# A change to a kernel

A Trainium2 kernel in Tile for eight cores. Each change is traced through the code before it is run; then its result is given, and at the end why.

## The inputs

From the reference program:

~~~python
kernel_name = 'mk_decoder_preln_d1_seqx_r4_babcd8'
~~~

The reference program's inputs, by name, type and shape, before any split over the cores:

~~~text
x: bfloat16 [2, 1024, 256]
ctx_768: bfloat16 [2, 77, 192]
L0_attn_Wq: bfloat16 [256, 256]
L0_attn_Wk: bfloat16 [256, 256]
L0_attn_Wv: bfloat16 [256, 256]
L0_attn_Wo: bfloat16 [256, 256]
L0_attn_pek: bfloat16 [513, 16]
L0_attn_pev: bfloat16 [513, 16]
L0_xattn_Wq: bfloat16 [256, 1024]
L0_xattn_Wk: bfloat16 [192, 1024]
L0_xattn_Wv: bfloat16 [192, 1024]
L0_xattn_Wo: bfloat16 [1024, 256]
L0_xattn_bo: bfloat16 [256]
L0_ffn_wg: bfloat16 [256, 8]
L0_ffn_W: bfloat16 [8, 256, 256]
L0_ffn_b: bfloat16 [8, 256]
~~~

## The kernel

This version passes the check below. Parts that the changes do not touch are left out, as marked.

~~~python
import contextlib
import concourse.bass as bass
import concourse.tile as tile
from concourse import mybir
from concourse.bass import AP
BF = mybir.dt.bfloat16
F32 = mybir.dt.float32
U32 = mybir.dt.uint32
ALU = mybir.AluOpType
ACTF = mybir.ActivationFunctionType
AX = mybir.AxisListType
NEG = -1.0e30
def input_shard_spec():
    return {
        "x": ("core_a", None, None),
        "ctx_768": ("core_a", None, None),
    }
def sap(t, off, dims):
    return AP(t.tensor, t.offset + off, [list(t.ap[0])] + [list(d) for d in dims])
def raw(t):
    return t.tensor if hasattr(t, "tensor") else t
def kernel(tc, ins, outs):
# ... lines 23 to 26 left out
    D = 256
    groups = [list(range(8))]
    with contextlib.ExitStack() as es:
        cst = es.enter_context(tc.tile_pool(name="cst", bufs=1))
        wrk = es.enter_context(tc.tile_pool(name="wrk", bufs=2))
        drm = es.enter_context(tc.tile_pool(name="drm", bufs=1, space=bass.MemoryType.DRAM))
        psA = es.enter_context(tc.tile_pool(name="psA", bufs=1, space=bass.MemoryType.PSUM))
        rot = {"S": 0, "T": 0, "D": 0, "L": 0}
        held = set()
        def turn(k, n):
            v = rot[k]
            while k == "S" and v in held:
                v = (v + 1) % n
            rot[k] = (v + 1) % n
            return v
        def bank(b, dt=F32):
            return psA.tile([128, 512 if dt is F32 else 1024], dt, tag="b%d%s" % (b, "f" if dt is F32 else "h"),
                            name="bk%d" % b, offset=2048 * b)
        def two(s):
            return psA.tile([128, 1024], F32, tag="two%d" % s, name="two%d" % s, offset=4096 * s)
        def ps2():
            return two(turn("S", 3))
        def pair(hold=False):
            s = turn("S", 3)
            if hold:
                held.add(s)
            return bank(2 * s), bank(2 * s + 1)
        def pst():
            return bank(6 + turn("T", 2), BF)
        def pst32():
            return bank(6 + turn("T", 2))
        def pd():
            return two(turn("D", 2))
        spare = [4, 5, 6, 7]
        def pl32():
            return bank(spare[turn("L", len(spare))])
        def plb():
            return bank(spare[turn("L", len(spare))], BF)
        ET = mybir.EngineType
# ... lines 66 to 68 left out
        att_cm = tc.tile_pool(name="att", bufs=1)
        att = att_cm.__enter__()
        jj_v = nc.vector.snap(nc.vector.partition_id() % 4)
        jj_a = nc.scalar.snap(nc.scalar.partition_id() % 4)
        def load(name, shp, src, eng=None):
            t = cst.tile(shp, BF, name=name)
            return t, (eng or nc.sync).dma_start(out=t[:], in_=src)
        pek = ins["L0_attn_pek"]
        pev = ins["L0_attn_pev"]
        x_own = cst.tile([128, 2, D], BF, name="x_own")
        def load_own(a, eng, jj):
            eng.dma_start(out=x_own[:, a, :], in_=AP(raw(x), (jj * 16 + 512 * a) * D, [[64 * D, 8], [D, 16], [1, D]]))
# ... lines 81 to 83 left out
        x_all = cst.tile([128, 8, D], BF, name="x_all")
        xflat = x[0, :, :]
        def load_x(hf):
            nc.sync.dma_start(out=x_all[:, 4 * hf:4 * hf + 4, :],
                              in_=xflat[512 * hf:512 * hf + 512, :].rearrange("(t p) d -> p t d", p=128))
        load_x(0)
        load_x(1)
        PK = drm.tile([400, 16], BF, name="PK")
        nc.sync.dma_start(out=PK[0:63, :], in_=AP(raw(pek), 0, [[0, 63], [1, 16]]))
        nc.sync.dma_start(out=PK[63:391, :], in_=pek[0:328, :])
        wqT = cst.tile([128, 2, D], BF, name="wqT")
        nc.sync.dma_start_transpose(out=wqT[:], in_=ins["L0_attn_Wq"][:, :])
        wkT = cst.tile([128, 2, D], BF, name="wkT")
        nc.sync.dma_start_transpose(out=wkT[:], in_=ins["L0_attn_Wk"][:, :])
        T2 = cst.tile([128, 384], BF, name="T2")
        nc.sync.dma_start_transpose(out=sap(T2, 0, [[384, 1], [1, 384]]), in_=AP(PK.tensor, PK.offset, [[16, 384], [1, 128]]))
        pev_n, _ = load("pev_n", [128, 2, 16], pev[1:257, :].rearrange("(a p) d -> p a d", p=128))
        pev0b, _ = load("pev0b", [128, 16], AP(raw(pev), 0, [[0, 128], [1, 16]]))
        pev0h, _ = load("pev0h", [128, 1], AP(raw(pev), 0, [[0, 8], [1, 16], [1, 1]]))
        def sel(out, base, pattern, mult, op, fill=0.0):
            nc.gpsimd.affine_select(out=out, in_=out, compare_op=op, fill=fill, base=base, pattern=pattern,
                                    channel_multiplier=mult)
        Qbd = att.tile([128, 2, 16, 16, 8], BF, name="Qbd")
        Qrl = att.tile([128, 2, 2, 16, 8, 8], BF, name="Qrl")
        def mm2(out, lhsT, rhs, start, stop=True):
            for z in range(2):
                nc.tensor.matmul(out=out[64 * z:64 * z + 64], lhsT=lhsT[:, 64 * z:64 * z + 64], rhs=rhs, start=start,
                                 stop=stop, skip_group_check=True)
        def tr2(out, in_):
            for z in range(2):
                nc.tensor.transpose(out=out[64 * z:64 * z + 64], in_=in_[:, 64 * z:64 * z + 64], identity=ident[:])
        idX = cst.tile([128, 8, 8, 16], BF, name="idX")
        warm = cst.tile([128, 512], BF, name="warm")
        nc.vector.memset(warm[:], 0.0)
        ident = cst.tile([128, 128], BF, name="ident")
# ... lines 119 to 124 left out
        e16 = cst.tile([128, 16], F32, name="e16")
        nc.vector.reduce_sum(out=e16[:], in_=sap(ident, 0, [[1, 16], [16, 8]]), axis=AX.X)
        f8 = cst.tile([128, 8], F32, name="f8")
        nc.vector.reduce_sum(out=f8[:], in_=sap(ident, 0, [[16, 8], [1, 16]]), axis=AX.X)
        bmask = cst.tile([128, 8], BF, name="bmask")
        nc.gpsimd.memset(bmask[:], 1.0)
        mstrip = cst.tile([128, 112], BF, name="mstrip")
# ... lines 132 to 135 left out
        cmask = cst.tile([128, 64], BF, name="cmask")
        nc.gpsimd.tensor_copy(out=cmask[:], in_=mstrip[:, bass.ds(48 - 16 * jj_p, 64)])
        pek0c = cst.tile([128, 1], F32, name="pek0c")
        pek0f = cst.tile([128, 1], F32, name="pek0f")
        nc.gpsimd.tensor_copy(out=pek0f[:], in_=pek0h[:])
        nc.gpsimd.tensor_scalar(out=pek0c[:], in0=pek0f[:], scalar1=0.25, scalar2=None, op0=ALU.mult)
        rm3 = cst.tile([128, 8, 16], F32, name="rm3")
        nc.gpsimd.memset(rm3[:], 1.0)
        sel(rm3[:], 0, [[-1, 8], [-8, 16]], 1, ALU.is_equal)
        rmask = cst.tile([128, 8], F32, name="rmask")
        rowsel = cst.tile([128, 16], BF, name="rowsel")
# ... lines 147 to 149 left out
        zt = cst.tile([128, 16], BF, name="zt")
        nc.gpsimd.memset(zt[:], 0.0)
        DV = drm.tile([512, 16], BF, name="DV")
        nc.gpsimd.dma_start(out=DV[0:128, :], in_=zt[:])
        nc.gpsimd.dma_start(out=DV[384:512, :], in_=zt[:])
        dpev = cst.tile([128, 2, 16], BF, name="dpev")
        Tp = cst.tile([128, 2, 320], BF, name="Tp")
        k2 = cst.tile([128, 8, 154], BF, name="k2")
        woC = cst.tile([128, 4, 256], BF, name="woC")
        eps = cst.tile([128, 1], F32, name="eps")
        nc.vector.memset(eps[:], 1e-5)
        wps = ps2()
        def keep_warm(n):
            for k in range(6 * n):
                nc.tensor.matmul(out=wps[:, 0:85], lhsT=warm[:, 0:128], rhs=warm[:, 0:85], start=True, stop=True)
        keep_warm(5)
        seq = [(0, i) for i in range(16)] + [(1, i) for i in range(15, -1, -1)]
        T0, T1 = 4, 24
        NP = 6
        ring = [att.tile([128, 1024], BF, name="P%d" % k) for k in range(NP)]
        Pb = []
        for t, (hh, i) in enumerate(seq):
            n, nb = 64 * (i + 1), (i + 2) // 2
            if T0 <= t < T1 and (hh == 0 or i % 2):
                P = ring[t % NP]
            else:
                P = att.tile([128, nb * 128], BF, name="Q%d" % t)
            if n < nb * 128:
                nc.vector.memset(P[:, n:nb * 128], 0.0)
            Pb.append(P)
        def ln_sum(xin, t):
            s6 = wrk.tile([128, 6], F32, tag="bnst", name="bnst", bufs=4)
            nc.vector.bn_stats(out=s6[:], in_=xin[:, t, :])
            return s6
        def ln_var(s6, t, mv):
            nc.vector.bn_aggr(out=mv[:, t, :], in_=s6[:])
        def ln_stat(xin, t, mv):
            ln_var(ln_sum(xin, t), t, mv)
        def ln_rstd(t0, t1, mv, rstd):
            lnv = wrk.tile([128, 8], F32, tag="lnv", name="lnv")
            nc.scalar.activation(out=lnv[:, t0:t1], in_=mv[:, t0:t1, 1], func=ACTF.Ln, bias=eps[:])
            nc.scalar.activation(out=rstd[:, t0:t1], in_=lnv[:, t0:t1], func=ACTF.Exp, scale=-0.5)
        def ln_apply(o, i, mean, rstd):
            nc.vector.tensor_scalar(out=o, in0=i, scalar1=mean, scalar2=rstd, op0=ALU.subtract, op1=ALU.mult)
        def transpose_x(xn, t0, m, xT, ev):
            p = pst()
            for ic in range(2):
                for t in range(m):
                    nc.tensor.transpose(out=p[:, (ic * m + t) * 128:(ic * m + t + 1) * 128],
                                        in_=xn[:, t0 + t, ic * 128:(ic + 1) * 128], identity=ident[:])
            ev(out=xT[:, :, t0 * 128:(t0 + m) * 128],
               in_=p[:, 0:2 * m * 128].rearrange("p (c t) -> p c t", c=2))
        mvo = cst.tile([128, 2, 2], F32, name="mvo")
        rso = cst.tile([128, 2], F32, name="rso")
        xo = cst.tile([128, 2, D], BF, name="xo")
        mva = cst.tile([128, 8, 2], F32, name="mva")
        rsa = cst.tile([128, 8], F32, name="rsa")
        nma = cst.tile([128, 8], F32, name="nma")
        xa = cst.tile([128, 8, D], BF, name="xa")
        xaT = cst.tile([128, 2, 1024], BF, name="xaT")
        xoT = cst.tile([128, 2, 256], BF, name="xoT")
        qT = cst.tile([128, 2, 256], BF, name="qT")
        kT = cst.tile([128, 2, 1024], BF, name="kT")
        def hot(p, n):
            for _ in range(n):
                nc.tensor.matmul(out=p[:, 0:512], lhsT=warm[:, 0:128], rhs=warm[:], start=True, stop=True)
        def transpose_g(t0):
            p = pst()
            for ic in range(2):
                for t in range(2):
                    tr2(p[:, (ic * 2 + t) * 128:(ic * 2 + t + 1) * 128], xa[:, t0 + t, ic * 128:(ic + 1) * 128])
            nc.scalar.copy(out=xaT[:, :, t0 * 128:(t0 + 2) * 128],
                           in_=p[:, 0:512].rearrange("p (c t) -> p c t", c=2))
            yield
        def apply_x(t, act=False):
            if act:
                nc.scalar.activation(out=xa[:, t, :], in_=x_all[:, t, :], func=ACTF.Identity,
                                     bias=nma[:, t:t + 1], scale=rsa[:, t:t + 1])
            else:
                ln_apply(xa[:, t, :], x_all[:, t, :], mva[:, t, 0:1], rsa[:, t:t + 1])
        def negmean_x(t0, t1):
            n = t1 - t0
            nc.vector.scalar_tensor_tensor(out=nma[:, t0:t0 + n], in0=mva[:, t0:t0 + n, 0], scalar=-1.0,
                                           in1=rsa[:, t0:t0 + n], op0=ALU.mult, op1=ALU.mult)
        def keys(hh, k0, k1, heat=0):
            pk = pst32()
            hot(pk, heat)
            for ic in range(2):
                mm2(pk[:, 0:k1 - k0], wkT[:, ic, hh * 128:(hh + 1) * 128], xaT[:, ic, k0:k1], ic == 0, ic == 1)
            yield
            nc.scalar.activation(out=kT[:, hh, k0:k1], in_=pk[:, 0:k1 - k0], func=ACTF.Identity, bias=pek0c[:], scale=0.25)
        def q_block(hh, i0, i1, eng):
            eng.tensor_tensor(out=Qbd[:, hh, i0:i1].rearrange("p i r h -> p (i r) h"),
                              in0=sap(qT, hh * 256 + i0 * 16, [[1, 16 * (i1 - i0)], [0, 8]]),
                              in1=sap(bmask, 0, [[0, 16 * (i1 - i0)], [1, 8]]), op=ALU.mult)
        def q_rel(h0, ps):
            for h in range(h0, h0 + 4):
                mm2(ps[:, (h - h0) * 256:(h - h0 + 1) * 256], idX[:, h].rearrange("p a b -> p (a b)"), qT[:, 0, :], True)
        def q_mask(h0, i0, i1):
            n = i1 - i0
            for rho in range(2):
                nc.vector.tensor_tensor(out=Qrl[:, rho, 0, i0:i1, :, h0:h0 + 4],
                                        in0=sap(qr[h0 // 4], i0 * 16 + rho * 8, [[16, n], [1, 8], [256, 4]]),
                                        in1=sap(bmask, 7, [[0, n], [-1, 8], [0, 4]]), op=ALU.mult)
        a0 = ln_sum(x_all, 0)
        a1 = ln_sum(x_all, 1)
        ln_var(a0, 0, mva)
        ln_var(a1, 1, mva)
        ln_rstd(0, 2, mva, rsa)
        a2 = ln_sum(x_all, 2)
        o0 = ln_sum(x_own, 0)
        ln_var(a2, 2, mva)
        o1 = ln_sum(x_own, 1)
        ln_var(o0, 0, mvo)
        ln_var(o1, 1, mvo)
        ln_rstd(0, 2, mvo, rso)
        for t in range(2):
            apply_x(t)
        keep_warm(7)
        transpose_x(xa, 0, 2, xaT, nc.scalar.copy)
        for t in range(2):
            ln_apply(xo[:, t, :], x_own[:, t, :], mvo[:, t, 0:1], rso[:, t:t + 1])
        keep_warm(2)
        transpose_x(xo, 0, 2, xoT, nc.scalar.copy)
        a3 = ln_sum(x_all, 3)
        a4 = ln_sum(x_all, 4)
        ln_var(a3, 3, mva)
        ln_var(a4, 4, mva)
        ln_rstd(2, 5, mva, rsa)
        keep_warm(2)
        pq = pst32()
        for hh in range(2):
            for ic in range(2):
                mm2(pq[:, hh * 256:hh * 256 + 256], wqT[:, ic, hh * 128:(hh + 1) * 128], xoT[:, ic, :], ic == 0, ic == 1)
        a5 = ln_sum(x_all, 5)
        a6 = ln_sum(x_all, 6)
        ln_var(a5, 5, mva)
        negmean_x(2, 5)
        nc.scalar.copy(out=qT[:].rearrange("p a b -> p (a b)"), in_=pq[:])
        for i0, i1 in ((4, 8), (8, 12), (12, 16)):
            q_block(0, i0, i1, nc.gpsimd)
        nc.gpsimd.tensor_tensor(out=dpev[:], in0=pev_n[:], in1=sap(pev0b, 0, [[0, 2], [1, 16]]), op=ALU.subtract)
        nc.gpsimd.dma_start(out=DV[128:384, :].rearrange("(a p) d -> p a d", p=128), in_=dpev[:])
        nc.gpsimd.memset(k2[:].bitcast(U32), 0)
        nc.gpsimd.memset(woC[:].bitcast(U32), 0)
        for _ in keys(0, 0, 256):
            pass
        apply_x(2)
        apply_x(4)
        ln_var(a6, 6, mva)
        a7 = ln_sum(x_all, 7)
        q_block(0, 0, 4, nc.vector)
        ln_var(a7, 7, mva)
        apply_x(3, True)
        keep_warm(3)
        qr = []
        for h0 in range(0, 8, 4):
            ps = ps2()
            q_rel(h0, ps)
            qr.append(ps)
        for rho in range(2):
            nc.vector.tensor_scalar(out=Tp[:, rho, :], in0=T2[:, bass.ds(56 - 8 * rho - 16 * jj_v, 320)],
                                    scalar1=pek0f[:], scalar2=0.25, op0=ALU.subtract, op1=ALU.mult)
        for h0 in range(0, 8, 4):
            q_mask(h0, 0, 4)
        for _ in transpose_g(2):
            pass
        ln_rstd(5, 8, mva, rsa)
        PT = att.tile([128, 9 * 16, 128], BF, name="PT")
        Ls = [cst.tile([128, 16], F32, name="Ls%d" % hh) for hh in range(2)]
        rsb = cst.tile([128, 16, 4, 16], BF, name="rsb")
        csb = cst.tile([128, 2, 2, 256], BF, name="csb")
        vsb = cst.tile([128, 8 * 256 + 32], BF, name="vsb")
        gbuf = cst.tile([128, 6 * 256 + 32], BF, name="gbuf")
        st = {}
        def pt_at(hh, kb, i):
            return (kb * 16 + i if hh == 0 else (8 - kb) * 16 + 15 - i) * 128
        def half():
            if "half" in st:
                return st.pop("half")
            s = turn("S", 3)
            st["half"] = 2 * s + 1
            return 2 * s
        def scores(t, heat=0):
            hh, i = seq[t]
            n = 64 * (i + 1)
            if n <= 512:
                b = half()
                S = bank(b)
            else:
                b = None
                S = ps2()
            k0 = 64 * i - 256
            st["bank", t] = b
            hot(S, heat)
            Qi = Qbd[:, hh, i].rearrange("p r h -> p (r h)")
            for c0 in range(0, n, 512):
                c1 = min(n, c0 + 512)
                mm2(S[:, c0:c1], Qi, kT[:, hh, c0:c1], True)
            for c0 in range(0, n, 512):
                c1 = min(n, c0 + 512)
                lo = max(c0, k0, 0)
                if lo >= c1:
                    continue
                for rho in range(2):
                    nc.tensor.matmul(out=S[64 * rho:64 * rho + 64, lo:c1],
                                     lhsT=Qrl[:, rho, hh, i].rearrange("p r h -> p (r h)"),
                                     rhs=Tp[:, rho, lo - k0:c1 - k0], start=False,
                                     stop=True, skip_group_check=True)
            mm2(S[:, n - 64:n], ident[:], cmask[:], False)
            st[t] = S
        def rowmax(t):
            hh, i = seq[t]
            n = 64 * (i + 1)
            nm = wrk.tile([128, 1], F32, tag="nm", name="nm", bufs=4)
            nc.vector.tensor_reduce(out=nm[:], in_=st[t][:, 0:n], axis=AX.X, op=ALU.max, negate=True)
            st[t] = (st[t], nm)
        def expo(t):
            hh, i = seq[t]
            n = 64 * (i + 1)
            S, nm = st[t]
            P = Pb[t]
            nc.scalar.activation(out=P[:, 0:n], in_=S[:, 0:n], func=ACTF.Exp, bias=nm[:],
                                 accum_out=Ls[hh][:, i:i + 1])
            st[t] = P
        def transp(t):
            hh, i = seq[t]
            nb = (i + 2) // 2
            P = st[t]
            if T0 <= t < T1:
                nc.sync.dma_start_transpose(
                    out=sap(PT, pt_at(hh, 0, i), [[(1 - 2 * hh) * 2048, nb], [1, 128]]), in_=P[:, 0:nb * 128])
                return
            tp = bank(st["bank", t], BF) if t >= 30 else pst()
            for kb in range(nb):
                tr2(tp[:, kb * 128:(kb + 1) * 128], P[:, kb * 128:(kb + 1) * 128])
            st[t] = tp
        def evac(t):
            hh, i = seq[t]
            nb = (i + 2) // 2
            if T0 <= t < T1:
                return
            tp = st.pop(t)
            nc.vector.tensor_copy(out=sap(PT, pt_at(hh, 0, i), [[(1 - 2 * hh) * 2048, nb], [1, 128]]),
               in_=tp[:, 0:nb * 128].rearrange("p (b q) -> p b q", q=128))
        sg = {}
        def content(hh, CR, g, kbs, first, lo=0, hi=16, base=None):
            base = g * 256 if base is None else base
            for kb in kbs:
                i0 = max(2 * kb, lo)
                for c in range(4):
                    h1 = g * 4 + c
                    h = hh * 8 + h1
                    nc.tensor.matmul(out=CR[32 * c:32 * c + 32, base + 16 * i0:base + 16 * hi],
                                     lhsT=vsb[:, kb * 256 + h * 16:kb * 256 + h * 16 + 32],
                                     rhs=sap(PT, pt_at(hh, kb, i0) + h1, [[(1 - 2 * hh) * 128, hi - i0], [8, 16]]),
                                     start=(first and kb == kbs[0]), stop=True, skip_group_check=True)
        def relat(hh, RT, r4, m0, m1, first):
            mstep = pt_at(hh, 1, 3) - pt_at(hh, 0, 1)
            for s in range(2):
                for o in range(3):
                    mm = max(m0, o)
                    if mm >= m1:
                        continue
                    for c in range(4):
                        r = 4 * r4 + c
                        e = 15 - r
                        w = 5 - (2 * o + s)
                        nc.tensor.matmul(out=RT[32 * c:32 * c + 32, r4, mm:m1, s, :],
                                         lhsT=gbuf[:, w * 256 + e * 16:w * 256 + e * 16 + 32],
                                         rhs=sap(PT, pt_at(hh, mm - o, 2 * mm + s) + r * 8,
                                                 [[mstep, m1 - mm], [1, 8]]),
                                         start=(first and s == 0 and o == 0), stop=True,
                                         skip_group_check=True)
        def rt_view(t, o, m):
            return t[:, o:o + 64 * m].rearrange("p (a m s h) -> p a m s h", a=4, m=m, s=2)
        zs = [cst.tile([128, 1024], F32, name="zs%d" % hh) for hh in range(2)]
        rL = [cst.tile([128, 16], F32, name="rL%d" % hh) for hh in range(2)]
        dC = [cst.tile([128, 16, 16], BF, name="dC%d" % hh) for hh in range(2)]
        dR = [cst.tile([128, 16, 8], BF, name="dR%d" % hh) for hh in range(2)]
        def inv_l(hh, lo, hi):
            nc.vector.reciprocal(out=rL[hh][:, lo:hi], in_=Ls[hh][:, lo:hi])
        def diag_l(hh, lo, hi, eng):
            n = hi - lo
            eng.tensor_tensor(out=dC[hh][:, lo:hi, :], in0=sap(rL[hh], lo, [[1, n], [0, 16]]),
                              in1=sap(rowsel, 0, [[0, n], [1, 16]]), op=ALU.mult)
            eng.tensor_tensor(out=dR[hh][:, lo:hi, :], in0=sap(rL[hh], lo, [[1, n], [0, 8]]),
                              in1=sap(rmask, 0, [[0, n], [1, 8]]), op=ALU.mult)
        def norm_c(hh, Z, lo, hi):
            for g in range(2):
                mm2(Z[:, g * 256 + lo * 16:g * 256 + hi * 16],
                    sg["selC"][:, 4 * g:4 * g + 4, :].rearrange("p a b -> p (a b)"),
                    dC[hh][:, lo:hi].rearrange("p a b -> p (a b)"), True)
        def norm_r(hh, Z, lo, hi):
            for r4 in range(4):
                mm2(Z[:, r4 * 128 + lo * 8:r4 * 128 + hi * 8],
                    sg["selR"][:, 4 * r4:4 * r4 + 4, :].rearrange("p a b -> p (a b)"),
                    dR[hh][:, lo:hi].rearrange("p a b -> p (a b)"), True)
        def zcols(t, o, lo, hi):
            return sap(t, o + lo * 16, [[256, 2], [1, (hi - lo) * 16]])
        def zrows(t, o, lo, hi):
            return sap(t, o + lo * 8, [[128, 4], [1, (hi - lo) * 8]])
        def finish_con(hh, C, co, cs, lo, hi):
            nc.vector.tensor_tensor(out=csb[:, hh, :, lo * 16:hi * 16], in0=sap(C, co, [[cs, 2], [1, (hi - lo) * 16]]),
                                    in1=zcols(zs[hh], 0, lo, hi), op=ALU.mult)
        def finish_rel(hh, R, ro, rs, lo, hi, h0=0, h1=8):
            n = hi - lo
            nc.vector.tensor_tensor(out=sap(rsb, hh * 512 + h0 * 64 + lo, [[16, 4], [1, n], [64, h1 - h0]]),
                                    in0=sap(R, ro + h0, [[rs, 4], [8, n], [1, h1 - h0]]),
                                    in1=sap(zs[hh], 512 + lo * 8 + h0, [[128, 4], [8, n], [1, h1 - h0]]), op=ALU.mult)
        def finish_values(hh, C, co, cs, R, ro, rs, lo, hi):
            finish_con(hh, C, co, cs, lo, hi)
            finish_rel(hh, R, ro, rs, lo, hi)
        def values0():
# ... lines 464 to 467 left out
            Z = pst32()
# ... lines 469 to 472 left out
            Z = pst32()
# ... lines 474 to 477 left out
            CC, CR = pst32(), pst32()
# ... lines 479 to 492 left out
        def values_in(k0):
            pv = pst32()
            for kb in range(2):
                for ic in range(2):
                    mm2(pv[:, kb * 256:(kb + 1) * 256], xaT[:, ic, (k0 + kb) * 128:(k0 + kb + 1) * 128],
                        W["wvT"][:, ic, :], ic == 0, ic == 1)
            yield
            (nc.scalar.copy, nc.vector.tensor_copy)[k0 // 2 % 2](out=vsb[:, k0 * 256:(k0 + 2) * 256], in_=pv[:])
        QR1 = wrk.tile([128, 8, 256], BF, tag="QR1", name="QR1", bufs=1)
        def rel_half1(h0):
            ps = pst32()
            for h in range(h0, h0 + 2):
                mm2(ps[:, (h - h0) * 256:(h - h0 + 1) * 256], idX[:, h].rearrange("p a b -> p (a b)"), qT[:, 1, :], True)
            yield
            (nc.scalar.copy, nc.vector.tensor_copy)[h0 // 2 % 2](out=QR1[:, h0:h0 + 2, :].rearrange("p a b -> p (a b)"), in_=ps[:])
        def rel_mask1():
            for i4 in range(12, -1, -4):
                q_block(1, i4, i4 + 4, nc.gpsimd)
                for rho in range(2):
                    nc.gpsimd.tensor_tensor(out=Qrl[:, rho, 1, i4:i4 + 4],
                                            in0=sap(QR1, i4 * 16 + rho * 8, [[16, 4], [1, 8], [256, 8]]),
                                            in1=sap(bmask, 7, [[0, 4], [-1, 8], [0, 8]]), op=ALU.mult)
        W = {}
        wfT = cst.tile([128, 2, 8, 256], BF, name="wfT")
        WD = drm.tile([256, 256], BF, name="WD")
        def late_loads():
            for nm in ("wv", "wo"):
                W[nm + "T"] = cst.tile([128, 2, D], BF, name=nm + "T")
# ... lines 521 to 525 left out
            W["ctx_n"] = cst.tile([77, 192], BF, name="ctx_n")
            nc.sync.dma_start(out=W["ctx_n"][:], in_=ctx[0, :, :])
            for nm in ("L0_xattn_Wk", "L0_xattn_Wv"):
                yield
                t = cst.tile([128, 2, 1024], BF, name=nm)
# ... lines 531 to 533 left out
        def late_loads2():
            W["wq2"], _ = load("wq2", [128, 2, 1024], ins["L0_xattn_Wq"].rearrange("(c p) o -> p c o", p=128))
            W["wg"], _ = load("wg", [128, 2, 8], ins["L0_ffn_wg"].rearrange("(c p) e -> p c e", p=128))
            W["bff"], _ = load("bff", [8, 256], ins["L0_ffn_b"][:, :])
            bo = ins["L0_xattn_bo"]
            W["bo_b"], _ = load("bo_b", [128, 256], AP(raw(bo), 0, [[0, 128], [1, 256]]))
            W["wo2"], _ = load("wo2", [128, 8, 256], ins["L0_xattn_Wo"].rearrange("(c p) f -> p c f", p=128))
        def tables():
            selR = cst.tile([128, 16, 32], BF, name="selR")
            nc.gpsimd.tensor_copy(out=selR[:], in_=sap(rowsel, 0, [[1, 16], [0, 32]]))
            selC = cst.tile([128, 8, 32], BF, name="selC")
            nc.gpsimd.tensor_copy(out=selC[:], in_=sap(rmask, 0, [[1, 8], [0, 32]]))
            sg.update(rowsel=rowsel, selR=selR, selC=selC)
            nc.gpsimd.memset(gbuf[:, 1536:1568], 0.0)
            nc.gpsimd.dma_start(out=gbuf[:, 0:1536].rearrange("p (w e) -> p w e", w=6),
                                in_=AP(DV.tensor, DV.offset + (768 - 256 * jj_p), [[16, 128], [1024, 6], [1, 256]]))
        def wo_tables():
            for c in range(4):
                nc.sync.dma_start(out=woC[32 * c:32 * c + 16, :, :],
                                  in_=AP(WD.tensor, WD.offset + c * 16 * 256, [[256, 16], [64 * 256, 4], [1, 256]]))
                nc.sync.dma_start(out=woR[32 * c:32 * c + 16, :, :],
                                  in_=AP(WD.tensor, WD.offset, [[256, 16], [16 * 256, 16], [1, 256]]))
        def ctx_tables():
            ctx_n = W["ctx_n"]
            tp = pst()
            ctxT = cst.tile([128, 2, 77], BF, name="ctxT")
            W.update(ctxT=ctxT)
            nc.tensor.transpose(out=tp[:, 0:77], in_=ctx_n[:, 0:128], identity=ident[0:77, 0:77])
            nc.tensor.transpose(out=tp[0:64, 128:205], in_=ctx_n[:, 128:192], identity=ident[0:77, 0:77])
            yield
            nc.scalar.copy(out=ctxT[:, 0, :], in_=tp[:, 0:77])
            nc.scalar.copy(out=ctxT[0:64, 1, :], in_=tp[0:64, 128:205])
        def ctx_keys(p0, b=None):
            ctxT, wk2 = W["ctxT"], W["L0_xattn_Wk"]
            pk = pst32() if b is None else bank(b)
            for pr in range(p0, p0 + 2):
                o = (pr - p0) * 128
                mm2(pk[:, o:o + 77], wk2[:, 0, pr * 128:(pr + 1) * 128], ctxT[:, 0, :], True, False)
                mm2(pk[:, o:o + 77], wk2[0:64, 1, pr * 128:(pr + 1) * 128], ctxT[0:64, 1, :], False)
            yield
            pkv = pk[:].rearrange("p (a b) -> p a b", b=128)
            for e in range(2):
                nc.scalar.mul(out=k2[64 * e:64 * e + 64, p0:p0 + 2, 77 * e:77 * e + 77],
                              in_=pkv[64 * e:64 * e + 64, 0:2, 0:77], mul=0.125)
        v2 = cst.tile([77, 16, 65], BF, name="v2")
        nc.gpsimd.memset(v2[:, :, 64:65], 1.0)
        def ctx_values(nn, b=None, ev=nc.scalar.copy):
            ctxT, wv2 = W["ctxT"], W["L0_xattn_Wv"]
            pv = pst32() if b is None else bank(b)
            nc.tensor.matmul(out=pv[0:77, :], lhsT=ctxT[:, 0, :], rhs=wv2[:, 0, nn * 512:(nn + 1) * 512],
                             start=True, stop=False)
            nc.tensor.matmul(out=pv[0:77, :], lhsT=ctxT[0:64, 1, :], rhs=wv2[0:64, 1, nn * 512:(nn + 1) * 512],
                             start=False, stop=True)
            yield
            ev(out=v2[:, nn * 8:nn * 8 + 8, 0:64], in_=pv[0:77, :].rearrange("p (h d) -> p h d", d=64))
        def order_tables():
            myk = cst.tile([128, 8, 16], F32, name="myk")
            nc.gpsimd.iota(myk[:], pattern=[[64, 8], [1, 16]], base=0, channel_multiplier=0,
                           allow_small_or_imprecise_dtypes=True)
            yield
            kp = cst.tile([128, 1], F32, name="kp")
            kdiv = cst.tile([128, 8], F32, name="kdiv")
            nc.gpsimd.iota(kdiv[:], pattern=[[48, 8]], base=0, channel_multiplier=1,
                           allow_small_or_imprecise_dtypes=True)
            kdm = cst.tile([128, 8], F32, name="kdm")
            nc.gpsimd.tensor_tensor(out=kdm[:], in0=kdiv[:], in1=bmask[:], op=ALU.mult)
            for w in (4, 2, 1):
                nc.gpsimd.tensor_tensor(out=kdm[:, 0:w], in0=kdm[:, 0:w], in1=kdm[:, w:2 * w], op=ALU.add)
            nc.gpsimd.tensor_copy(out=kp[:], in_=kdm[:, 0:1])
            yield
            ktab = cst.tile([128, 8, 8], F32, name="ktab")
            for b0 in range(2):
                for b1 in range(2):
                    nc.gpsimd.iota(ktab[:, 4 * b0:4 * b0 + 4, 4 * b1:4 * b1 + 4], pattern=[[-16, 4], [16, 4]],
                                   base=1024 * (b1 - b0), channel_multiplier=0, allow_small_or_imprecise_dtypes=True)
            kk = cst.tile([128, 8], F32, name="kk")
            nc.gpsimd.tensor_copy(out=kk[:], in_=ktab[:].rearrange("p c k -> p (c k)")[:, bass.ds(8 * pid_p, 8)])
            nc.gpsimd.tensor_scalar(out=kk[:], in0=kk[:], scalar1=kp[:], scalar2=None, op0=ALU.add)
            bef = cst.tile([128, 8, 128], BF, name="bef")
            for c in range(8):
                yield
                nc.gpsimd.tensor_scalar(out=bef[:, c, :], in0=myk[:].rearrange("p i r -> p (i r)"),
                                        scalar1=kk[:, c:c + 1], scalar2=None, op0=ALU.is_gt)
            yield
            b8 = cst.tile([128, 8], F32, name="b8")
            nc.gpsimd.memset(b8[:], 0.0)
            nc.gpsimd.memset(b8[:, 4:8], 1.0)
            b1 = cst.tile([128, 1], F32, name="b1")
            nc.gpsimd.tensor_copy(out=b1[:], in_=b8[:, bass.ds(pid_p, 1)])
            B1 = cst.tile([128, 128], BF, name="B1")
            nc.gpsimd.tensor_copy(out=B1[:], in_=sap(b1, 0, [[0, 128]]))
            ones = cst.tile([128, 128], BF, name="ones")
            nc.gpsimd.memset(ones[:], 1.0)
            iota8 = cst.tile([128, 8], U32, name="iota8")
            nc.gpsimd.iota(iota8[:], pattern=[[1, 8]], base=0, channel_multiplier=0)
            yield
            nc.gpsimd.tensor_tensor(out=f8[:, 0:4], in0=f8[:, 0:4], in1=f8[:, 4:8], op=ALU.add)
            Pm = cst.tile([128, 4, 2, 128], BF, name="Pm")
            nc.gpsimd.memset(Pm[:].bitcast(U32), 0)
            for c in range(4):
                yield
                for a in range(2):
                    nc.gpsimd.tensor_tensor(out=sap(Pm, (c * 2 + a) * 128 + c, [[16, 8], [4, 4]]),
                                            in0=sap(e16, 8 * a, [[1, 8], [0, 4]]), in1=sap(f8, 0, [[0, 8], [1, 4]]),
                                            op=ALU.mult)
            W.update(bef=bef, B1=B1, ones=ones, iota8=iota8, Pm=Pm)
        def woR_zero():
            nc.gpsimd.memset(woR[:].bitcast(U32), 0)
        woR = cst.tile([128, 16, 256], BF, name="woR")
        CR1 = None
        Z1 = None
        def values1(t):
            nonlocal CR1, Z1
            if t == 28:
                CR1 = pair(True)
            if t == 29:
                inv_l(1, 4, 16)
                diag_l(1, 4, 16, nc.gpsimd)
            if t == 30 or t == 31:
                content(1, CR1[0], t - 30, [2, 3, 4, 5, 6, 7], t == 30)
        fill = {
            0: [lambda: once(q_mask, 4, 4, 16), lambda: once(apply_x, 5, True), lambda: once(apply_x, 6)],
            1: [lambda: once(apply_x, 7, True), lambda: transpose_g(4), lambda: once(rmasks), lambda: once(tables)],
            2: [lambda: transpose_g(6), lambda: once(woR_zero)],
            3: [lambda: keys(0, 512, 1024)],
            5: [lambda: rel_half1(0)],
            6: [lambda: rel_half1(2)],
            7: [lambda: rel_half1(4)],
            8: [lambda: rel_half1(6)],
            9: [lambda: keys(1, 0, 512), lambda: once(rel_mask1)],
            10: [lambda: keys(1, 512, 1024)],
            11: [ctx_tables],
            12: [lambda: values_in(0)],
            14: [lambda: values_in(4)],
            16: [values0, lambda: ctx_values(0)],
            17: [order_tables],
            13: [lambda: values_in(2), lambda: ctx_keys(0)],
            15: [lambda: values_in(6), lambda: ctx_keys(2)],
            24: [lambda: once(wo_tables), lambda: once(late_loads2)],
        }
        def rmasks():
            nc.vector.reduce_sum(out=rmask[:], in_=rm3[:], axis=AX.X)
        def once(f, *a):
            f(*a)
            return iter(())
        def step():
            active[:] = [g for g in active if next(g, "end") != "end"]
        active = [late_loads()]
        step()
        scores(0)
        scores(1)
        for _ in keys(0, 256, 512):
            pass
        negmean_x(5, 8)
        rowmax(0)
        q_mask(0, 4, 16)
        for t in range(33):
            if t + 2 < 32:
                scores(t + 2)
            if t + 1 < 32:
                rowmax(t + 1)
            if t < 32:
                expo(t)
            step()
            if t == 32:
                transp(31)
                Z1 = pair(True)
                inv_l(1, 0, 4)
                diag_l(1, 0, 4, nc.vector)
                norm_c(1, Z1[0], 0, 16)
                norm_r(1, Z1[1], 0, 16)
                evac(31)
                nc.scalar.copy(out=zs[1][:, 0:512], in_=Z1[0][:])
                nc.scalar.copy(out=zs[1][:, 512:1024], in_=Z1[1][:])
            elif t == 31:
                transp(30)
                evac(30)
            elif t >= 26:
                transp(t - 2)
                evac(t - 2)
                if t == 30:
                    transp(29)
                    evac(29)
            elif 0 < t < 25:
                transp(t - 1)
                evac(t - 1)
            active += [f() for f in fill.get(t, ())]
            step()
            values1(t)
        while active:
            step()
        acc1 = [pst32(), pst32()]
        def wo_bias(a):
            for ic in range(2):
                nc.tensor.matmul(out=acc1[a][:, 0:256], lhsT=sap(pev0h, 0, [[0, 128]]),
                                 rhs=W["woT"][:, ic, :], start=False, stop=True, skip_group_check=True)
        def wo_con(a):
            for hg in range(4):
                nc.tensor.matmul(out=acc1[a][:, 0:256], lhsT=csb[:, hg // 2, hg % 2, a * 128:(a + 1) * 128],
                                 rhs=woC[:, hg, :], start=(hg == 0), stop=True, skip_group_check=True)
        for g in range(2):
            content(1, CR1[0], g, [0, 1], False)
        for r4 in range(4):
            relat(1, rt_view(CR1[1], 0, 8), r4, 0, 8, r4 == 0)
        finish_con(1, CR1[0], 0, 256, 0, 16)
        finish_rel(1, CR1[1], 0, 128, 0, 16, 0, 4)
        finish_rel(1, CR1[1], 0, 128, 0, 16, 4, 8)
        held.clear()
        yr = [*pair(), *pair()]
        def wo_rel():
            for h0 in range(8):
                for h in (h0, h0 + 8):
                    hh = h // 8
                    for c in range(4):
                        nc.tensor.matmul(out=yr[c][64 * hh:64 * hh + 64, 0:256],
                                         lhsT=rsb[32 * c:32 * c + 32, h].rearrange("p a b -> p (a b)"),
                                         rhs=woR[32 * c:32 * c + 32, h, :],
                                         start=(h0 == 0), stop=True, skip_group_check=True)
        wo_con(0)
        wo_bias(0)
        wo_rel()
        wo_con(1)
        wo_bias(1)
        ysb = [cst.tile([128, 256], BF, name="ysb%d" % c) for c in range(4)]
        for c in range(4):
            (nc.vector.tensor_copy, nc.scalar.copy)[c % 2](out=ysb[c][:], in_=yr[c][:, 0:256])
        late_g = []
        x1 = cst.tile([128, 2, 256], F32, name="x1")
        mv2 = cst.tile([128, 2, 2], F32, name="mv2")
        rs2 = cst.tile([128, 2], F32, name="rs2")
        xn2 = cst.tile([128, 2, 256], BF, name="xn2")
        xn2T = [cst.tile([128, 2, 128], BF, name="xn2T%d" % a) for a in range(2)]
        for a in range(2):
            for c in range(4):
                nc.tensor.matmul(out=acc1[a][:, 0:256], lhsT=W["Pm"][:, c, a, :],
                                 rhs=ysb[c][:], start=False, stop=True, skip_group_check=True)
        late_g.append(ctx_keys(4, 2))
        next(late_g[-1])
        late_g.append(ctx_keys(6, 3))
        next(late_g[-1])
        late_g.append(ctx_values(1, 1, nc.vector.tensor_copy))
        next(late_g[-1])
        def x1_add(a):
            nc.vector.tensor_tensor(out=x1[:, a, :], in0=x_own[:, a, :], in1=acc1[a][:, 0:256], op=ALU.add)
        x1_add(0)
        b0 = ln_sum(x1, 0)
        ln_var(b0, 0, mv2)
        x1_add(1)
        ln_rstd(0, 1, mv2, rs2)
        next(late_g[0], None)
        b1 = ln_sum(x1, 1)
        ln_apply(xn2[:, 0, :], x1[:, 0, :], mv2[:, 0, 0:1], rs2[:, 0:1])
        ln_var(b1, 1, mv2)
        ln_rstd(1, 2, mv2, rs2)
        pool_order.__exit__(None, None, None)
        att_cm.__exit__(None, None, None)
        late = es.enter_context(tc.tile_pool(name="late", bufs=1, reuse_waits="tile"))
        def ln_T(xn, xnT, a, b, ev):
            p = bank(b, BF)
            for ic in range(2):
                nc.tensor.transpose(out=p[:, ic * 128:(ic + 1) * 128], in_=xn[:, a, ic * 128:(ic + 1) * 128],
                                    identity=ident[:])
            ev(out=xnT[a][:].rearrange("p c t -> p (c t)"), in_=p[:, 0:256])
        q2 = [late.tile([128, 8, 128], BF, name="q2_%d" % a) for a in range(2)]
        def x_q(a, o0, b, ev):
            p = bank(b)
            for oc in range(4):
                for ic in range(2):
                    nc.tensor.matmul(out=p[:, oc * 128:(oc + 1) * 128],
                                     lhsT=W["wq2"][:, ic, (o0 + oc) * 128:(o0 + oc + 1) * 128],
                                     rhs=xn2T[a][:, ic, :], start=(ic == 0), stop=(ic == 1))
            qp[a, o0] = p
            if ev:
                x_qev(a, o0, ev)
        qp = {}
        def x_qev(a, o0, ev):
            ev(out=q2[a][:, o0:o0 + 4, :].rearrange("p a b -> p (a b)"), in_=qp[a, o0][:])
        x1b = late.tile([128, 2, 256], F32, name="x1b")
        nc.gpsimd.tensor_tensor(out=x1b[:], in0=x1[:], in1=sap(W["bo_b"], 0, [[0, 2], [1, 256]]), op=ALU.add)
        nm2 = [[late.tile([128, 128], BF, name="nm2%d%d" % (a, h)) for h in range(2)] for a in range(2)]
# ... lines 814 to 816 left out
        nmT = [[late.tile([128, 128], BF, name="nmT%d%d" % (a, h)) for h in range(2)] for a in range(2)]
        p2T = [[late.tile([77, 8, 128], BF, name="p2T%d%d" % (a, h)) for h in range(2)] for a in range(2)]
        a2 = [late.tile([128, 16, 64], BF, name="a2_%d" % a) for a in range(2)]
        a2T = [late.tile([128, 8, 128], BF, name="a2T%d" % a) for a in range(2)]
        rden = late.tile([128, 2, 16], F32, name="rden")
        x2 = late.tile([128, 2, 256], F32, name="x2")
        def x_max(a, half, b2):
            p = two(b2)
            for k in range(4):
                o = (k // 2) * 512 + (k % 2) * 154
                nc.tensor.matmul(out=p[:, o:o + 154], lhsT=q2[a][:, 4 * half + k, :], rhs=k2[:, 4 * half + k, :],
                                 start=True, stop=True)
            nc.vector.tensor_reduce(out=nm2[a][half][:, 0:8].rearrange("p (x y) -> p x y", x=2),
                                    in_=sap(p, 0, [[512, 2], [77, 4], [1, 77]]), axis=AX.X, op=ALU.max, negate=True)
        def x_maxT(a, half, b, ev):
            tp = bank(b, BF)
            nc.tensor.transpose(out=tp[:, 0:128], in_=nm2[a][half][:], identity=ident[:])
            ev(out=nmT[a][half][:], in_=tp[:, 0:128])
        def xcol(h1):
            return (h1 % 2) * 512 + (h1 // 2) * 128
        def x_qk(a, half, b2, heat=0):
            ps = two(b2)
            hot(ps, heat)
            for h1 in range(8):
                h = half * 8 + h1
                e = h % 2
                nc.tensor.matmul(out=ps[0:77, xcol(h1):xcol(h1) + 128],
                                 lhsT=k2[64 * e:64 * e + 64, h // 2, 77 * e:77 * e + 77],
                                 rhs=q2[a][64 * e:64 * e + 64, h // 2, :], start=(h1 < 2), stop=True,
                                 skip_group_check=True)
            return ps
        def x_exp(a, half, ps):
            for h1 in range(8):
                h = half * 8 + h1
                nc.tensor.matmul(out=ps[0:77, xcol(h1):xcol(h1) + 128], lhsT=sap(ident, h1, [[0, 77]]),
                                 rhs=nmT[a][half][:], start=False, stop=True, skip_group_check=True)
            nc.scalar.activation(out=p2T[a][half][:].rearrange("p (h e) q -> p e h q", e=2),
                                 in_=ps[0:77, :].rearrange("p (e h q) -> p e h q", e=2, h=4), func=ACTF.Exp)
        def x_av(a, h0, h1, b, heat=0):
            p = bank(b)
            hot(p, heat)
            for h in range(h0, h1):
                nc.tensor.matmul(out=p[:, (h - h0) * 65:(h - h0 + 1) * 65], lhsT=p2T[a][h // 8][:, h % 8, :],
                                 rhs=v2[:, h, :], start=True, stop=True)
            yield
            n = h1 - h0
            pv = p[:, 0:n * 65].rearrange("p (h d) -> p h d", d=65)
            nc.vector.reciprocal(out=rden[:, a, h0:h1], in_=pv[:, :, 64])
            nc.vector.tensor_tensor(out=a2[a][:, h0:h1, :], in0=pv[:, :, 0:64],
                                    in1=sap(rden, a * 16 + h0, [[1, n], [0, 64]]), op=ALU.mult)
        def x_aT(a, p0, p1, b, ev):
            p = bank(b, BF)
            for pr in range(p0, p1):
                nc.tensor.transpose(out=p[:, (pr - p0) * 128:(pr - p0 + 1) * 128],
                                    in_=a2[a][:, 2 * pr:2 * pr + 2, :].rearrange("p h d -> p (h d)"), identity=ident[:])
            yield
            ev(out=a2T[a][:, p0:p1, :].rearrange("p a b -> p (a b)"), in_=p[:, 0:(p1 - p0) * 128])
        def x_out(a, b, heat=0):
            p = bank(b)
            hot(p, heat)
            for pr in range(8):
                nc.tensor.matmul(out=p[:, 0:256], lhsT=a2T[a][:, pr, :], rhs=W["wo2"][:, pr, :],
                                 start=(pr == 0), stop=(pr == 7))
            yield
            nc.vector.tensor_tensor(out=x2[:, a, :], in0=x1b[:, a, :], in1=p[:, 0:256], op=ALU.add)
        mv3 = cst.tile([128, 2, 2], F32, name="mv3")
        rs3 = cst.tile([128, 2], F32, name="rs3")
        xn3 = cst.tile([128, 2, 256], BF, name="xn3")
        xn3T = [cst.tile([128, 2, 128], BF, name="xn3T%d" % a) for a in range(2)]
        oh = cst.tile([128, 2, 8], BF, name="oh")
        ohf = [cst.tile([128, 8], F32, name="ohf%d" % a) for a in range(2)]
        lg = {}
        gate = cst.tile([128, 2], F32, name="gate")
        mx = [cst.tile([128, 8], F32, name="mx%d" % a) for a in range(2)]
        ix = [cst.tile([128, 8], U32, name="ix%d" % a) for a in range(2)]
        def moe_logits(a, b):
            plg = lg[a] = bank(b)
            for ic in range(2):
                nc.tensor.matmul(out=plg[:, 0:8], lhsT=xn3T[a][:, ic, :], rhs=W["wg"][:, ic, :],
                                 start=(ic == 0), stop=(ic == 1))
        def moe_top(a):
            nc.vector.max(out=mx[a][:], in_=lg[a][:, 0:8])
            nc.vector.max_index(out=ix[a][:], in_max=mx[a][:], in_values=lg[a][:, 0:8])
            for o in (oh[:, a, :], ohf[a][:]):
                nc.vector.tensor_tensor(out=o, in0=W["iota8"][:], in1=sap(ix[a], 0, [[0, 8]]), op=ALU.is_equal)
        def moe_gate(a):
            nmx = wrk.tile([128, 1], F32, tag="nmx", name="nmx")
            ex = wrk.tile([128, 8], F32, tag="ex", name="ex")
            sm = wrk.tile([128, 1], F32, tag="sm", name="sm")
            nc.vector.tensor_scalar(out=nmx[:], in0=mx[a][:, 0:1], scalar1=-1.0, scalar2=None, op0=ALU.mult)
            nc.scalar.activation(out=ex[:], in_=lg[a][:, 0:8], func=ACTF.Exp, bias=nmx[:], accum_out=sm[:])
            nc.vector.reciprocal(out=gate[:, a:a + 1], in_=sm[:])
        ys = [[late.tile([128, 2, 256], BF, name="ys%d%d" % (a, e)) for e in range(4)] for a in range(2)]
        fp = {}
        def moe_ffn(a, e2, b):
            p = fp[a, e2] = bank(b)
            for ic in range(2):
                nc.tensor.matmul(out=p[:], lhsT=xn3T[a][:, ic, :],
                                 rhs=wfT[:, ic, 2 * e2:2 * e2 + 2, :].rearrange("p a b -> p (a b)"),
                                 start=(ic == 0), stop=(ic == 1))
        def moe_take(a, e2, on_act):
            p = fp.pop((a, e2))
            if on_act:
                for e in range(2):
                    nc.scalar.mul(out=ys[a][e2][:, e, :], in_=p[:, e * 256:(e + 1) * 256],
                                  mul=ohf[a][:, 2 * e2 + e:2 * e2 + e + 1])
            else:
                nc.vector.tensor_tensor(out=ys[a][e2][:], in0=p[:].rearrange("p (e f) -> p e f", e=2),
                                        in1=sap(ohf[a], 2 * e2, [[1, 2], [0, 256]]), op=ALU.mult)
        vcopy, acopy = nc.vector.tensor_copy, nc.scalar.copy
        def end(*gs):
            for g in gs:
                next(g, None)
        def begin(g):
            next(g)
            return g
# ... lines 933 to 981 left out
        o1 = begin(x_out(1, 3))
        ln_rstd(0, 1, mv3, rs3)
        hot(bank(2), 1)
        ln_apply(xn3[:, 0, :], x2[:, 0, :], mv3[:, 0, 0:1], rs3[:, 0:1])
# ... lines 986 to 992 left out
        moe_top(0)
        ln_rstd(1, 2, mv3, rs3)
        moe_ffn(0, 1, 5)
        moe_take(0, 0, True)
# ... lines 997 to 1002 left out
        ohall = cst.tile([128, 8, 16], BF, name="ohall")
# ... lines 1004 to 1008 left out
        gT = cst.tile([8, 2, 128], BF, name="gT")
        accs = [bank(6), bank(7)]
        def moe_sum(a):
            acc = accs[a]
            nc.tensor.matmul(out=acc[:, 0:256], lhsT=gT[:, a, :], rhs=W["bff"][:], start=True, stop=False)
            for e in range(8):
                nc.tensor.matmul(out=acc[:, 0:256], lhsT=ident[:], rhs=ys[a][e // 2][:, e % 2, :], start=False,
                                 stop=(e == 7))
# ... lines 1017 to 1047 left out
        lt = cst.tile([128, 2, 8], F32, name="lt")
        ls = cst.tile([128, 2], F32, name="ls")
        keep = cst.tile([128, 2], F32, name="keep")
        ob = [late.tile([128, 256], BF, name="ob%d" % a) for a in range(2)]
        nc.vector.tensor_tensor(out=lt[:], in0=oh[:], in1=pl[:, 0:16].rearrange("p (a e) -> p a e", a=2), op=ALU.mult)
        nc.vector.reduce_sum(out=ls[:], in_=lt[:], axis=AX.X)
        nc.vector.scalar_tensor_tensor(out=keep[:], in0=ls[:], scalar=256.0, in1=gate[:], op0=ALU.is_lt, op1=ALU.mult)
        for a in range(2):
            if a == 1:
                moe_sum(1)
            nc.vector.scalar_tensor_tensor(out=ob[a][:], in0=accs[a][:, 0:256], scalar=keep[:, a:a + 1],
                                           in1=x2[:, a, :], op0=ALU.mult, op1=ALU.add)
        every = late.tile([128, 4096], BF, name="every")
        ev2 = [every[64 * a:64 * a + 64, :] for a in range(2)]
# ... lines 1062 to 1074 left out
~~~

## The check

Each version is built for the chip and then run in the instruction-level simulator with its race detector on. The run must end, and the outputs must be finite and agree with the reference within bounds. A version can fail by a data race, a semaphore race, a deadlock, NaN or inf, wrong values, a read of memory that it has not written, or a refusal by the build. The simulator fills memory that was never written with NaN and refuses most reads of bytes that still belong to an earlier tile. Tile gives a tile its slot at its first write; tiles of one tag take their slots in the order in which the code first writes them, while other ready work may be reordered; a deadlock over slots is found when the kernel is built.

## Change 1, to the kernel above

~~~diff
--- before.py
+++ after.py
@@ -286,7 +286,7 @@
         ln_var(a5, 5, mva)
         negmean_x(2, 5)
         nc.scalar.copy(out=qT[:].rearrange("p a b -> p (a b)"), in_=pq[:])
-        for i0, i1 in ((4, 8), (8, 12), (12, 16)):
+        for i0, i1 in ((0, 4), (4, 8), (8, 12), (12, 16)):
             q_block(0, i0, i1, nc.gpsimd)
         nc.gpsimd.tensor_tensor(out=dpev[:], in0=pev_n[:], in1=sap(pev0b, 0, [[0, 2], [1, 16]]), op=ALU.subtract)
         nc.gpsimd.dma_start(out=DV[128:384, :].rearrange("(a p) d -> p a d", p=128), in_=dpev[:])
@@ -298,23 +298,25 @@
         apply_x(4)
         ln_var(a6, 6, mva)
         a7 = ln_sum(x_all, 7)
-        q_block(0, 0, 4, nc.vector)
         ln_var(a7, 7, mva)
         apply_x(3, True)
-        keep_warm(3)
+        ln_rstd(5, 8, mva, rsa)
+        for rho in range(2):
+            nc.vector.tensor_scalar(out=Tp[:, rho, :], in0=T2[:, bass.ds(56 - 8 * rho - 16 * jj_v, 320)],
+                                    scalar1=pek0f[:], scalar2=0.25, op0=ALU.subtract, op1=ALU.mult)
+        keep_warm(1)
         qr = []
         for h0 in range(0, 8, 4):
             ps = ps2()
             q_rel(h0, ps)
             qr.append(ps)
-        for rho in range(2):
-            nc.vector.tensor_scalar(out=Tp[:, rho, :], in0=T2[:, bass.ds(56 - 8 * rho - 16 * jj_v, 320)],
-                                    scalar1=pek0f[:], scalar2=0.25, op0=ALU.subtract, op1=ALU.mult)
+        negmean_x(5, 8)
+        apply_x(5, True)
+        apply_x(6)
         for h0 in range(0, 8, 4):
             q_mask(h0, 0, 4)
         for _ in transpose_g(2):
             pass
-        ln_rstd(5, 8, mva, rsa)
         PT = att.tile([128, 9 * 16, 128], BF, name="PT")
         Ls = [cst.tile([128, 16], F32, name="Ls%d" % hh) for hh in range(2)]
         rsb = cst.tile([128, 16, 4, 16], BF, name="rsb")
@@ -652,8 +654,8 @@
             if t == 30 or t == 31:
                 content(1, CR1[0], t - 30, [2, 3, 4, 5, 6, 7], t == 30)
         fill = {
-            0: [lambda: once(q_mask, 4, 4, 16), lambda: once(apply_x, 5, True), lambda: once(apply_x, 6)],
-            1: [lambda: once(apply_x, 7, True), lambda: transpose_g(4), lambda: once(rmasks), lambda: once(tables)],
+            0: [lambda: once(q_mask, 4, 4, 16), lambda: once(apply_x, 7, True)],
+            1: [lambda: transpose_g(4), lambda: once(rmasks), lambda: once(tables)],
             2: [lambda: transpose_g(6), lambda: once(woR_zero)],
             3: [lambda: keys(0, 512, 1024)],
             5: [lambda: rel_half1(0)],
@@ -682,9 +684,9 @@
         step()
         scores(0)
         scores(1)
+        keep_warm(2)
         for _ in keys(0, 256, 512):
             pass
-        negmean_x(5, 8)
         rowmax(0)
         q_mask(0, 4, 16)
         for t in range(33):
~~~

### Trace

1. Hunks in order.
 - Pool's `q_block` loop gains block (0,4), writing `Qbd[:,0,0:4]`.
 - The vector `q_block(0,0,4)` is removed. `ln_rstd(5,8)` (`lnv`, `rsa`) and the `Tp` writes move up. `keep_warm(3)` becomes `keep_warm(1)` on `wps`.
 - `negmean_x(5,8)`, `apply_x(5,True)` and `apply_x(6)` move before `q_mask` (`nma`, `xa`).
 - `fill[0]` loses those `apply_x` calls, and `apply_x(7,True)` moves from `fill[1]` to trip 0.
 - `keep_warm(2)`, 12 matmuls into `wps`, is added after `scores(1)`.
 - The later `negmean_x(5,8)` is removed.

2. Is the Pool `q_block(0,0,4)` legal and in time? It reads `qT`, written by `nc.scalar.copy(out=qT...`, and `bmask`. Both are SBUF, and so is `Qbd`; PSUM is the only memory closed to GpSimd. For `i0=0,i1=4` the input is 64 values by 8, matching `[4,16,8]`. The first reader is `scores(0)`, through `Qi = Qbd[:, hh, i]`, later in code, so the read-after-write edge is on the tile.

3. Does `ln_rstd(5,8)` read finished statistics? `ln_var` for tiles 5, 6 and 7 is above it, `ln_var(a7, 7, mva)` the nearest. `lnv` has two slots, and each call fully consumes its own columns, here 5:8. Closed.

4. `Tp` reads `T2` and `pek0f`, both written far above. With `jj_v=3, rho=1` the offset is 0; with `jj_v=0, rho=0` it is 56, ending at 376 of 384. Its readers are the `scores` matmuls.

5. `negmean_x(5,8)` needs `mva` and `rsa` columns 5..7. Step 3 places their writers above it. `apply_x(5,True)` reads `nma[:,5:6]`, just written; `apply_x(6)` uses `mva` and `rsa`. `apply_x(7,True)` in trip 0 finds column 7 of `nma` written. `transpose_g(4)` at trip 1 reads `xa` 4 and 5, and `transpose_g(6)` at trip 2 reads 6 and 7; all are written by trip 0. Nothing else touches these columns between.

6. Which banks does the added `keep_warm(2)` hit? `wps = ps2()` takes `turn("S",3)`=0: `two0`, bytes 0..4095, banks 0 and 1. The two `qr` tiles take 1 and 2, leaving `rot["S"]`=0. `scores(0)` has n=64, so `half()` gives s=0 and `bank(0)`; `scores(1)` pops bank 1. Both overlap `wps`, and the new matmuls use `wps[:, 0:85]` with `start=True` after them in code. If executed there, they would overwrite S columns 0..63 of trip 0 before `rowmax(0)`.

7. Can that placement occur? The release of `wps` depends on all its accessors, including these 12 matmuls. `bank(0)` and `bank(1)` get their bytes at their first write, after that release. The clobbering order is therefore shut out; `scores(0)` must wait for `keep_warm(2)`.

8. Does this close a cycle? `scores(0)` waits on the release, and the release waits on the warm matmuls. These read `warm`, set once by `nc.vector.memset(warm[:], 0.0)`, and write `wps`; their only predecessors are that memset and earlier `keep_warm` writes. None reads `S`, `Qbd`, `kT` or `Tp`. They are ready work and may be placed ahead of the blocked first writes, so the printed lines give no cycle. A cycle would need PE held to code order. Lines 66 to 68, where `pool_order` is presumably set, are left out; its name points to Pool, and nothing printed pins PE.

9. Could warm matmuls split the score accumulation and clear bits? The Trainium skill on PSUM says a `first_mm` matmul clears the whole bank over the written quadrants. By step 7 the last one precedes the first `scores(0)` matmul; PE matmuls start and complete in program order, so `mm2(S..., True)` then sets its own bits.

10. Are the other banks shifted? The diff adds no `turn` call. `scores(2)` still takes bank 2 over `qr[0]`, after `q_mask(0,4,16)`; `scores(4)` takes bank 4 at trip 2, after `q_mask(4,4,16)` at trip 0. Banks 6 and 7 keep their order. `late_loads` and `values0` are partly left out but unchanged.

11. Weighing: the moved reads all have writers above them. The riskiest access is the late `keep_warm(2)` on `wps` over banks 0 and 1. The line that closes it is `lhsT=warm[:, 0:128], rhs=warm[:, 0:85]`, which depends on nothing in the score tiles and so can be scheduled first. A pass is the likelier forecast; the remaining risk is a slot deadlock if PE order is pinned.

Verdict before the run: it passes the check (chance of passing: 57 in 100).

### Result

The version deadlocked.

~~~text
concourse.bass_interp.DeadlockException: Deadlock detected!
Tile bk0_492 (needed by I-493, InstMatmult from kernel.py::110) is waiting for a slot of tag 'b0f' of pool 'psA' (bufs=1); live tiles on the bytes of that tag's free slots: two0_189.
If tiles on the same bytes must be live at the same time, give one of them other bytes, for example with offset= or a larger ring window.
Core 0, ins I-494, InstMatmult from kernel.py::110 deadlocked waiting for instruction I-493, InstMatmult from kernel.py::110 to start in instruction I-494
Core 0, ins I-495, InstMatmult from kernel.py::357 deadlocked waiting for instruction I-493, InstMatmult from kernel.py::110 to start in instruction I-495
Core 0, ins I-495, InstMatmult from kernel.py::357 deadlocked waiting for instruction I-494, InstMatmult from kernel.py::110 to start in instruction I-495
Core 0, ins I-496, InstMatmult from kernel.py::357 deadlocked waiting for instruction I-495, InstMatmult from kernel.py::357 to start in instruction I-496
Core 0, ins I-497, InstMatmult from kernel.py::110 deadlocked waiting for instruction I-496, InstMatmult from kernel.py::357 to start in instruction I-497
Core 0, ins I-497, InstMatmult from kernel.py::110 deadlocked waiting for instruction I-495, InstMatmult from kernel.py::357 to start in instruction I-497
Core 0, ins I-498, InstMatmult from kernel.py::110 deadlocked waiting for instruction I-497, InstMatmult from kernel.py::110 to start in instruction I-498
Core 0, ins I-500, InstMatmult from kernel.py::110 deadlocked waiting for instruction I-498, InstMatmult from kernels/tile_own_2
~~~

## Trying a fix

Line 110 is the matmul in `mm2`. I-493, its first use in `scores(0)`, needs bk0_492 of tag b0f, whose bytes two0_189 still holds. That tile is `wps`. It is released only after its last accessor, and the added `keep_warm(2)` puts twelve accessors behind `scores(0)` and `scores(1)` in code. I-494 to I-498 queue behind I-493; the listing is cut in the I-500 line. Steps 7 and 8 found the wait but let the warm matmuls go first. TensorE evidently kept code order, likely through left-out lines, which closes the cycle. The repair tried puts no `wps` access after `bank(0)` is first written. `keys` already takes `heat`, which warms its own bank at the same place; moving the call above `scores(0)` would lose that place.

~~~diff
--- before.py
+++ after.py
@@ -685,6 +685,5 @@
         scores(0)
         scores(1)
-        keep_warm(2)
-        for _ in keys(0, 256, 512):
+        for _ in keys(0, 256, 512, 2):
             pass
         rowmax(0)
~~~

The last `wps` access is again `keep_warm(1)`, before `scores(0)`. The two `hot` matmuls cover 1024 columns against 1020 and write bank 7, last held by `keys(0, 0, 256)`, whose copy comes earlier. The key matmul then starts with `start=True` and only its 256 columns are read. No `turn` is added. The remaining risk is another fault of the moved statistics or `Tp` writes, hidden by the deadlock; their producers all precede them, so a pass is likely. Chance of passing: 88 in 100.

The patched version passed the check.

The run confirms that the deadlock is gone with warm matmuls kept between `scores(1)` and the key matmuls; the patched version was not run on a chip. The patch cures the fault. It gives up only the target `wps`: the warming now waits for bank 7 to be free. That left-out lines hold TensorE to code order was a guess, which the pass does not test. The printed lines show no second place to mend.

## Why change 1 failed

The deciding rule comes from the description of Tile: a tile is released only after all its accessors, so one late write extends its life past every tile that was to take over its bytes and is first written earlier in the code. That the late write is not moved forward comes from the run.

The reason for that order is not printed. It is likely an order kept among the TensorE instructions: `scores(0)`, with n=64, has six matmuls, I-493 to I-498, so I-500 comes after it, most likely in `scores(1)`, yet it waits for I-498, the last of `scores(0)`, in another bank. A wait for a slot of `b1f` alone would not name I-498.

Before the change, position protected these lines: the printed `keep_warm` calls all stood ahead of `scores(0)` in code.

On a chip. The build stops while the instructions are being ordered, so no program exists and nothing reaches a chip.

The trace in hindsight. Step 8 went wrong: "They are ready work and may be placed ahead of the blocked first writes". It assumed, without a line to support it, that the scheduler would hoist twelve later matmuls over earlier ones on the same engine. "nothing printed pins PE" was taken as freedom to reorder, which is not shown. That other ready work may be reordered does not promise that a later use of an old tile will be moved up to free a slot where the engine is held to code order.

Steps 6 and 7 hold, and with TensorE held to the code order of the calls they make the deadlock. Step 11 repeated the error by naming the empty dependence of `warm` as the closing line, and step 9's conclusion leaned on the same placement.

To carry over. When a change adds a use of an old PSUM tile, compare its place with the first write of any later tile that takes over the same bytes, under its own tag or, through `offset=`, under another. If the old use comes later in the code on the same engine, and that engine is held to code order, do not count on the scheduler to move it earlier.
